# A change to a kernel

A Trainium2 kernel in raw Bass. Each change is traced through the code before it is run; then its result is given, and at the end why.

## The inputs

From the reference program:

~~~python
kernel_name = 'mk_recurrent_d2_jaxref_r4_bf0de0'
~~~

The reference program's inputs, by name, type and shape:

~~~text
L0_attn_x: float32 [4, 2048, 256]
L0_attn_Wqkv: float32 [768, 256]
L0_attn_Wout: float32 [256, 256]
L0_ffn_weight_fp8: float32 [256, 256]
L0_ffn_bias: float32 [256]
L0_ffn_input_scale: float32 [1]
L0_ffn_weight_scale: float32 [1]
L1_attn_wq: float32 [256, 256]
L1_attn_bq: float32 [256]
L1_attn_wk: float32 [256, 256]
L1_attn_bk: float32 [256]
L1_attn_wv: float32 [256, 256]
L1_attn_bv: float32 [256]
L1_attn_wo: float32 [256, 256]
L1_attn_bo: float32 [256]
L1_ffn_wg: float32 [256, 8]
L1_ffn_w1: float32 [8, 256, 1024]
L1_ffn_b1: float32 [8, 1024]
L1_ffn_w2: float32 [8, 1024, 256]
L1_ffn_b2: float32 [8, 256]
~~~

## The kernel

This version passes the check below. Parts that the changes do not touch are left out, as marked.

~~~python
from contextlib import ExitStack
import numpy as np
import concourse.bass as bass
from concourse import mybir
ALU = mybir.AluOpType
ACT = mybir.ActivationFunctionType
AX = mybir.AxisListType.X
F32 = mybir.dt.float32
F32R = mybir.dt.float32r
BF16 = mybir.dt.bfloat16
F16 = mybir.dt.float16
F8 = mybir.dt.float8e4
I32 = mybir.dt.int32
U32 = mybir.dt.uint32
P = 128
B, M, D = 4, 2048, 256
T = B * M
H, HD = 16, 16
SEG, DIL, BLK = 512, 8, 64
NSEG = T // SEG
SPB = M // SEG
KN = SEG // DIL
NBLK = SEG // BLK
DC = D // P
TT = SEG // P
NT = T // P
E, TOPK, HID = 8, 2, 1024
CAP = TOPK * ((T + E - 1) // E)
# ... lines 29 to 33 left out
G = 4
NG = H // G
NGROUPS = B * NG
NQT = M // P
HW = 32
PIECE = 3
PART = 2
HALF = P // 2
PAIRS = G // 2
STACK = 3 * HD
ROWS = STACK + PART
Q_PARTS = (0, 0, 1)
K_PARTS = (0, 1, 0)
LIFT = 2.0 ** 15
# ... lines 48 to 51 left out
    def __init__(self, nc, ctx, prefix, counts, dma, bare=()):
# ... lines 53 to 63 left out
    def wait(self, e, name, n, j):
        e.wait_ge(self.sem[name], self.at(name, n, j))
    def done(self, ins, name):
        return ins.then_inc(self.sem[name], self.unit[name])
class Steps:
    def __init__(self, e, sem, base, ev=None):
        self.e, self.sem, self.base, self.n, self.ev = e, sem, base, 0, ev
        self.last, self.seen = None, {}
    def then(self, ins):
        self.n += 1
        self.last = self.sem, self.base + self.n
        return ins.then_inc(self.sem, 1)
    def mark(self, ins, name, step=None):
        key = name, self.at if step is None else step
        self.seen[key] = self.seen.get(key, 0) + 1
        self.last = self.ev.sem[name], self.ev.at(name, key[1], self.seen[key])
        return self.ev.done(ins, name)
    def step(self, n):
        self.at = n
    def settle(self, passed=None):
        self.e.wait_ge(*self.last)
        if passed is not None:
            self.e.sem_inc(passed, 1)
def layers_phase(nc, io, dram, keep):
    with ExitStack() as ctx:
        def sb(name, shape, dt=F32):
            return ctx.enter_context(nc.sbuf_tensor("a_" + name, shape, dt))
        def ps(name, shape, dt=F32):
            return ctx.enter_context(nc.psum_tensor("a_" + name, shape, dt))
        ident = sb("ident", [P, P])
        headmask = sb("headmask", [P, H // DC])
        rope = sb("rope", [P, 2, M])
# ... lines 96 to 139 left out
        xn1 = sb("xn1", [P, TT, D])
        x1h = sb("x1h", [P, DC, SEG], F32R)
        x1l = sb("x1l", [P, DC, SEG], F32R)
        wqk1h = sb("wqk1h", [P, DC, 4 * P], F32R)
        wqk1l = sb("wqk1l", [P, DC, 4 * P], F32R)
        wvg1h = sb("wvg1h", [P, DC, D + E], F32R)
        wvg1l = sb("wvg1l", [P, DC, D + E], F32R)
        qk = sb("qk", [P, 2, 2, SEG])
        rot = sb("rot", [P, 2, 2, SEG])
        prod = sb("prod", [P, 2, SEG])
        prod1 = sb("prod1", [P, 2, SEG])
        part = [sb(f"part{i}", [P, 2, 2, SEG], F16) for i in range(PART)]
# ... lines 152 to 161 left out
        v32 = sb("v32", [P, TT, H, HW])
        logit = sb("logit", [P, TT, E])
        tb = ps("tb", [P, DC, SEG])
        pb = ps("pb", [P, 2, SEG])
        kv = ps("kv", [P, SEG])
        sc = ps("sc", [P, 2, SEG])
# ... lines 168 to 179 stand in the diff
        consts = ctx.enter_context(nc.semaphore("a_consts"))
        ready = ctx.enter_context(nc.semaphore("a_ready"))
        passed = ctx.enter_context(nc.semaphore("a_passed"))
        dve_step = ctx.enter_context(nc.semaphore("a_dve_step"))
        setup_step = ctx.enter_context(nc.semaphore("a_setup_step"))
        bounds = ctx.enter_context(nc.semaphore("a_bounds"))
        summed = ctx.enter_context(nc.semaphore("a_summed"))
        widest = ctx.enter_context(nc.semaphore("a_widest"))
        scaled = ctx.enter_context(nc.semaphore("a_scaled"))
        high1 = ctx.enter_context(nc.semaphore("a_high1"))
        low1 = ctx.enter_context(nc.semaphore("a_low1"))
        NCONST = 13
        pool_step = ctx.enter_context(nc.semaphore("a_pool_step"))
        def rotary(c):
            return [rope[:, i, c * SEG:(c + 1) * SEG].unsqueeze(1).to_broadcast([P, 2, SEG]) for i in range(2)]
        with nc.Block() as block:
            @block.sync
            def _(sp):
# ... lines 198 to 212 left out
                for out, in_ in loads:
                    sp.dma_start(out, in_).then_inc(consts, 16)
                def load(m):
                    b, c = m // SPB, m % SPB
                    src = io["x"][b, c * SEG:(c + 1) * SEG, :]
                    ev.done(sp.dma_start(x[:, m % 2], src.rearrange("(t p) d -> p t d", p=P)), f"x_in{m % 2}")
# ... lines 219 to 221 left out
                def store_parts(n):
                    b, c = n // SPB, n % SPB
                    for i in range(PART):
                        ev.wait(sp, f"p{i + 1}", n, i + 1)
                        for m in range(2):
                            for f in range(2):
                                dst = dram["qk"][m, i, b * H:(b + 1) * H, f, :, c * SEG:(c + 1) * SEG]
                                ev.done(sp.dma_start(dst, part[i][:, m, f, :]), "qk_out")
                def store_values(n):
                    b, c = n // SPB, n % SPB
                    ev.wait(sp, "vjc", n, 4)
                    for hg in range(NG):
                        dst = dram["v"][b * NG + hg, c * SEG:(c + 1) * SEG, :]
                        ev.done(sp.dma_start(dst.rearrange("(t p) w -> p t w", p=P),
                                             v32[:, :, hg * G:(hg + 1) * G, :].rearrange("p t h w -> p t (h w)")),
                                "v_out")
                    ev.wait(sp, "lc", n, 4)
                    ev.done(sp.dma_start(dram["logits"][:, n * TT:(n + 1) * TT, :], logit[:]), "l_out")
                load(0)
                load(1)
                for m in range(NSEG):
                    if m >= 1:
                        store_tokens(dram["xn1"], xn1, m - 1, "xn1")
                    if m >= 2:
                        store_parts(m - 2)
                    store_tokens(dram["x1"], x1, m, "x1")
                    if m + 2 < NSEG:
                        load(m + 2)
                    if m >= 1:
# ... lines 251 to 258 stand in the diff
            def _(pool):
                def inverse_root(st, n, i, var, rs, normed):
                    ev.wait(pool, var, n, 1)
                    ev.wait(pool, normed, n, 0)
                    st.step(n)
# ... lines 264 to 276 left out
                def rotate(st, n):
                    st.step(n)
                    cos, sin = rotary(n % SPB)
                    ev.wait(pool, "pjc", n, 4)
                    ev.wait(pool, "p2", n, 0)
                    if n + 2 < NSEG:
                        ev.wait(pool, "quant", n + 2, 1)
                    st.then(pool.tensor_tensor(rot[:, :, 1, :], qk[:, :, 0, :], sin, ALU.mult))
                    st.then(pool.tensor_tensor(prod1[:], qk[:, :, 1, :], cos, ALU.mult))
                    st.settle()
                    st.mark(pool.tensor_tensor(rot[:, :, 1, :], rot[:, :, 1, :], prod1[:], ALU.add), "rot1")
                def rest(st, n):
                    st.step(n)
                    ev.wait(pool, "p1", n, 1)
                    ev.wait(pool, "qk_out", n, 0)
                    st.mark(pool.tensor_tensor(part[1][:, :, 1, :], rot[:, :, 1, :], part[0][:, :, 1, :], ALU.subtract), "p2")
                def find_bounds():
                    pool.memset(onesc[:], 1.0).then_inc(bounds, 1)
                    pool.wait_ge(consts, 16 * NCONST)
# ... lines 296 to 299 left out
                    pool.sem_inc(passed, 1)
                    pool.tensor_scalar(norms[:], norms[:], float(D), 0.0, ALU.mult, ALU.add).then_inc(bounds, 1)
                    pool.wait_ge(bounds, 4)
                    pool.tensor_tensor(norms[:], norms[:], bias2[:], ALU.add).then_inc(bounds, 1)
                    pool.wait_ge(bounds, 5)
                    pool.tensor_tensor(bound[:], norms[:, ::2], norms[:, 1::2], ALU.add).then_inc(bounds, 1)
# ... lines 306 to 308 left out
                for m in range(NSEG):
                    if m >= 2:
                        rotate(st, m - 2)
                    if m + 1 < NSEG:
                        inverse_root(st, m + 1, 0, "var", "rstd", "xn")
                    if m >= 2:
                        rest(st, m - 2)
# ... lines 316 to 323 stand in the diff
                def sum_squares():
                    pe.wait_ge(bounds, 2)
                    pe.sem_inc(passed, 1)
                    squares = ez[:].rearrange("p t d -> p (t d)").rearrange("p (k n) -> p k n", k=DC)
                    for j in range(4):
                        for k in range(DC):
                            last = pe.matmul(ob[:, j:j + 1], squares[:, k, j * P:(j + 1) * P], onesc[:, 0:1],
# ... lines 331 to 333 left out
                    pe.sem_inc(passed, 1)
                    pe.transpose(ob[0:2, P:2 * P], bound[:], ident[:]).then_inc(summed, 1)
                def spread_bounds():
                    pe.wait_ge(widest, 2)
                    pe.matmul(ob[:, 3 * P:3 * P + 2], onesc[0:2, :], spread[:], start=True, stop=True).then_inc(summed, 1)
                sum_squares()
                pe.wait_ge(ready, 1)
# ... lines 341 to 362 left out
                def queries(m, f):
                    if m >= 2:
                        ev.wait(pe, "pjc", m - 2, 3 + f)
# ... lines 366 to 395 left out
                def turn(m, g):
                    ev.wait(pe, "oc", m, g + 1)
# ... lines 398 to 412 left out
                def turn_heads(m):
                    ev.wait(pe, "norm", m, 4)
                    ev.wait(pe, "tr1l", m, 0)
# ... lines 416 to 424 left out
                def turn_second(n):
                    ev.wait(pe, "xn1", n, 1)
                    turn_tokens(xn1, "tr1")
                def project1(n, j):
# ... lines 429 to 432 left out
                    if j == 0:
                        ev.wait(pe, "tr1l", n, DC)
                    if j >= 2:
                        ev.wait(pe, "pjc", n, j - 1)
                    elif n + 1 < NSEG:
                        ev.wait(pe, "ffc", n + 1, j + 1)
                    else:
                        ev.wait(pe, "pjc", n - 1, 3 + j)
                    cols = slice(j * P, (j + 1) * P)
                    for k in range(DC):
                        pe.matmul(pb[:, j % 2, :], wqk1h[:, k, cols], x1h[:, k, :], start=(k == 0), stop=False)
                        pe.matmul(pb[:, j % 2, :], wqk1h[:, k, cols], x1l[:, k, :], start=False, stop=False)
                        last = pe.matmul(pb[:, j % 2, :], wqk1l[:, k, cols], x1h[:, k, :], start=False, stop=(k == DC - 1))
                    ev.done(last, "pj")
# ... lines 447 to 453 stand in the diff
                        ev.wait(pe, "oc", n + 1, 4)
                    else:
                        ev.wait(pe, "vjc", n, 0)
# ... lines 457 to 465 stand in the diff
                for f in range(DC):
                    queries(0, f)
                for m in range(NSEG):
                    n, more = m - 1, m + 1 < NSEG
# ... lines 470 to 509 left out
            def _(act):
                act.wait_ge(consts, 16 * NCONST)
                act.wait_ge(summed, 1)
                act.activation(norms[:], ob[:, 0:4], ACT.Copy).then_inc(summed, 1)
                act.wait_ge(ready, 1)
# ... lines 515 to 526 left out
                def second_normed(n):
                    ev.wait(act, "xn1_out", n, 0)
                    ev.wait(act, "tr1", n, 0)
# ... lines 530 to 534 left out
                def second_turned(n):
                    ev.wait(act, "tr1", n, 1)
                    ev.wait(act, "vj", n, 0)
                    copy_turned(x1h, "tr1c")
                def high_weights():
                    act.wait_ge(scaled, 1)
                    act.activation(wqk1h[:], wqk1[:], ACT.Copy).then_inc(high1, 1)
                    act.activation(wvg1h[:], wvg1[:], ACT.Copy).then_inc(high1, 1)
                def projected(n, j):
                    if n < 0:
                        return
                    ev.wait(act, "pj", n, j + 1)
                    if j == 0:
                        ev.wait(act, "rot", n, 0)
                        ev.wait(act, "rot1", n, 0)
                    ev.done(act.activation(qk[:, j // 2, j % 2, :], pb[:, j % 2, :], ACT.Identity,
                                           bias=bqk1[:, j:j + 1]), "pjc")
                def part0(n):
                    ev.wait(act, "rot", n, 1)
                    ev.wait(act, "rot1", n, 1)
                    ev.wait(act, "qk_out", n, 0)
                    ev.done(act.activation(part[0][:], rot[:], ACT.Copy), "p1")
                def logits(n, t):
                    if n < 0:
                        return
                    ev.wait(act, "vj", n, t + 1)
# ... lines 561 to 567 stand in the diff
                    ev.wait(act, "clip", m, 0)
                    copy_turned(xnT, "trc")
                def squared(m):
                    ev.wait(act, "clip", m, 1)
                    ev.wait(act, "quant", m, 0)
# ... lines 573 to 598 left out
                for m in range(NSEG):
# ... lines 600 to 636 left out
                        widened(m + 1, 1)
                    logits(n, 3)
                n = NSEG - 1
                second_normed(n)
                second_turned(n)
# ... lines 642 to 650 stand in the diff
                setup = Steps(dve, setup_step, 0)
                dve.wait_ge(consts, 16 * NCONST)
                setup.then(dve.tensor_scalar(wf[:], wf[:], w_scale[:, 0:1], None, ALU.mult))
                setup.settle()
                setup.then(dve.tensor_copy(wf_piece[0][:], wf[:]))
                setup.settle()
                setup.then(dve.tensor_tensor(wf_rest[:], wf[:], wf_piece[0][:], ALU.subtract))
# ... lines 658 to 672 left out
                dve.tensor_reduce(largest[:], ob[0:2, P:2 * P], AX, ALU.max).then_inc(widest, 1)
                dve.wait_ge(widest, 1)
                dve.tensor_scalar(spread[:], ident[0:2, 0:2], largest[:, 0:1], None, ALU.mult).then_inc(widest, 1)
                dve.sem_inc(ready, 1)
                def scale_weights():
                    n = [2]
                    def then(ins):
                        n[0] += 1
                        ins.then_inc(widest, 1)
                        dve.wait_ge(widest, n[0])
# ... lines 683 to 696 left out
                    dve.sem_inc(scaled, 1)
# ... lines 698 to 761 left out
                def residual(st, m, half):
# ... lines 763 to 775 left out
                    ev.wait(dve, "xn1", m, 0)
                    st.mark(dve.tensor_tensor(x1[:], x[:, m % 2], ez[:], ALU.add), "x1", m)
                def low_tokens(st, n):
                    for k in range(DC):
                        ev.wait(dve, "tr1c", n, k + 1)
                        st.mark(dve.tensor_tensor(x1l[:, k, :], tb[:, k, :], x1h[:, k, :].bitcast(F32), ALU.subtract), "tr1l", n)
                def low_weights():
                    dve.wait_ge(high1, 2)
                    dve.tensor_tensor(wqk1l[:], wqk1[:], wqk1h[:].bitcast(F32), ALU.subtract).then_inc(low1, 1)
                    dve.tensor_tensor(wvg1l[:], wvg1[:], wvg1h[:].bitcast(F32), ALU.subtract).then_inc(low1, 1)
                def rotate(st, n, half):
                    cos, sin = rotary(n % SPB)
                    if half == 0:
                        ev.wait(dve, "pjc", n, 4)
                        ev.wait(dve, "p1", n, 0)
                        st.then(dve.tensor_tensor(rot[:, :, 0, :], qk[:, :, 0, :], cos, ALU.mult))
                        st.then(dve.tensor_tensor(prod[:], qk[:, :, 1, :], sin, ALU.mult))
                    else:
                        st.settle()
                        st.mark(dve.tensor_tensor(rot[:, :, 0, :], rot[:, :, 0, :], prod[:], ALU.subtract), "rot", n)
                def rest(st, n):
                    ev.wait(dve, "p1", n, 1)
                    ev.wait(dve, "qk_out", n, 0)
                    st.mark(dve.tensor_tensor(part[1][:, :, 0, :], rot[:, :, 0, :], part[0][:, :, 0, :], ALU.subtract), "p2", n)
                def values1(st, n, t):
                    if n < 0:
                        return
                    ev.wait(dve, "vj", n, t + 1)
# ... lines 804 to 810 stand in the diff
                    ev.wait(dve, "rstd", m, 0)
                    find_norm(st, x[:, m % 2], 0, m, "var")
                def second_norm(st, m):
                    st.settle()
                    ev.wait(dve, "rstd1", m, 0)
                    find_norm(st, x1, 1, m, "var1")
# ... lines 817 to 821 left out
                for m in range(NSEG):
# ... lines 823 to 850 left out
                    if n >= 0:
                        rotate(st, n, 0)
                    values1(st, n, 3)
                    if n >= 0:
                        rotate(st, n, 1)
                    else:
                        low_weights()
# ... lines 858 to 868 stand in the diff
            return ctx.enter_context(nc.sbuf_tensor("r_" + name, shape, dt))
        def sem(name):
            return ctx.enter_context(nc.semaphore("r_" + name))
        KT = TOPK * NT
        before = sb("before", [P, P], BF16)
        ones = sb("ones", [P, P], BF16)
        onesf = sb("onesf", [P, KT])
        expert = sb("expert", [P, E])
        spill = sb("spill", [P, TOPK, NT])
        unfilled = sb("unfilled", [P, P], I32)
        logit = sb("logit", [P, NT, E])
        score = sb("score", [P, NT, E])
        rest = sb("rest", [P, NT, E])
# ... lines 882 to 889 left out
        place = sb("place", [P, KT, E])
        loc = sb("loc", [P, KT])
        valid = sb("valid", [P, KT])
        slotf = sb("slotf", [P, KT])
        destf = sb("destf", [P, KT])
        loads, zeroed, shifted, weights, hots, prefix, step = map(
            sem, ("loads", "zeroed", "shifted", "weights", "hots", "prefix", "step"))
# ... lines 897 to 905 stand in the diff
            sp.dma_start(dram["table"][0:NSLOT, :].rearrange("(p f) o -> p (f o)", p=P), unfilled[:]).then_inc(table_zero, 16)
        def wait_placed(pool):
            pool.wait_ge(table_zero, 16)
            pool.wait_ge(placed, 1)
        def prefix_sums(pe):
            pe.wait_ge(hots, 1)
            for out, w in ((inside, before), (totals, ones)):
# ... lines 913 to 916 left out
        def weigh(act):
            act.wait_ge(shifted, 1)
            act.activation(score[:], logit[:], ACT.Exp).then_inc(weights, 1)
# ... lines 920 to 922 left out
        def choose(dve):
            def then(ins):
                steps[0] += 1
                ins.then_inc(step, 1)
                dve.wait_ge(step, steps[0])
# ... lines 928 to 931 left out
            dve.tensor_copy(unfilled[:], flat(spill)).then_inc(zeroed, 1)
            then(dve.tensor_reduce(total[:], logit[:], AX, ALU.max))
            dve.tensor_tensor(logit[:], logit[:], wide(total[:]), ALU.subtract).then_inc(shifted, 1)
# ... lines 935 to 955 left out
            def then(ins):
                steps[0] += 1
                ins.then_inc(step, 1)
                dve.wait_ge(step, steps[0])
# ... lines 960 to 974 left out
            then(dve.tensor_copy(flat(keep["mark"]), destf[:]))
# ... lines 976 to 980 left out
        self.load, self.zero_table, self.wait_placed, self.prefix_sums, self.weigh = (
            load, zero_table, wait_placed, prefix_sums, weigh)
        self.choose, self.find_places = choose, find_places
class FirstLoads:
    def __init__(self, nc, ctx, io, dram):
        def sb(name, shape, dt=F32):
            return ctx.enter_context(nc.sbuf_tensor("e_" + name, shape, dt))
        HC = HID // P
        self.ident = sb("ident", [P, P])
# ... lines 990 to 999 left out
        self.consts = ctx.enter_context(nc.semaphore("e_consts"))
        self.io, self.dram = io, dram
# ... lines 1002 to 1025 left out
class LastLoads:
    HELD = 2
    SLOTS = HELD + 4
    def __init__(self, nc, ctx, io, dram, soon):
        def sb(name, shape, dt=F32):
            return ctx.enter_context(nc.sbuf_tensor("f_" + name, shape, dt))
        self.ident = soon.ident
# ... lines 1033 to 1041 left out
        self.consts = ctx.enter_context(nc.semaphore("f_consts"))
        self.io, self.dram = io, dram
    def load(self, sp, n):
        for name, dst in (("y", self.y), ("x1", self.x1)):
            k = n % self.SLOTS
            src = self.dram[name][n * SEG:(n + 1) * SEG, :].rearrange("(t p) d -> p t d", p=P)
            self.into.done(sp.dma_start(dst[k], src), f"{name}{k}")
    def load_first(self, sp):
        for dst, src in ((self.wo[:], self.io["wo1T"].rearrange("(k p) n -> p k n", p=P)),
                         (self.bo[:], self.io["bo1"].partition_broadcast(P))):
# ... lines 1052 to 1057 left out
def attend_phase(nc, io, dram, keep, soon):
    with ExitStack() as ctx:
        def sb(name, shape, dt=F32):
            return ctx.enter_context(nc.sbuf_tensor("at_" + name, shape, dt))
        def ps(name, shape, dt=F32):
            return ctx.enter_context(nc.psum_tensor("at_" + name, shape, dt))
        NBUF, NE, NST, NP1 = 3, 4 * G, 3, 2
        QROWS = G * NQT
        ident = sb("ident", [P, P])
        identb = sb("identb", [P, P], BF16)
        key_mask = sb("key_mask", [P, 2, P], BF16)
        query_mask = sb("query_mask", [P, 2, P], BF16)
        qs = sb("qs", [P, NBUF, PAIRS, M], F16)
        ks = sb("ks", [P, NBUF, PAIRS, M], F16)
# ... lines 1072 to 1082 left out
        p1 = ps("p1", [P, NP1, 2, SEG])
        so = ps("so", [P, NST + 1, SEG])
        ob = so[:, NST, :]
        lift = ex[0:PART, 0:PAIRS * M // (2 * SEG), :].bitcast(F16)
        route = Route(nc, ctx, io, dram, keep, so[:, 0:2, :].rearrange("p a q -> p (a q)"),
                      so[:, 2:4, :].rearrange("p a q -> p (a q)"))
        steps = []
        for qc in range(SPB):
            first = TT * qc
# ... lines 1092 to 1161 left out
        ev = Events(nc, ctx, "at", counts, {"m_in", "y_out0", "y_out1"})
        for i in range(NBUF):
            ev.unit[f"in{i}"] = 16 * NLOAD
        consts = ctx.enter_context(nc.semaphore("at_consts"))
        ready = ctx.enter_context(nc.semaphore("at_ready"))
        passed = ctx.enter_context(nc.semaphore("at_passed"))
        setup = ctx.enter_context(nc.semaphore("at_setup"))
# ... lines 1169 to 1193 stand in the diff
                            for s, i in enumerate(parts):
                                at = a * HALF + s * HD
                                heads = dram["qk"][m, i].rearrange("(g p a) f j t -> g p a (f j) t", p=PAIRS, a=2)
                                src = heads[g, :, a].rearrange("o p r t -> r (o p) t")
                                sp.dma_start(rows[at:at + HD, r], src).then_inc(ev.sem[f"in{r}"], 16)
                    for f in range(2):
                        src = dram["v"][g, f * (M // 2):(f + 1) * (M // 2), :].rearrange("o (t p) w -> p (o t) w", p=P)
                        sp.dma_start(vs[:, r, f * (NQT // 2):(f + 1) * (NQT // 2)], src).then_inc(ev.sem[f"in{r}"], 16)
# ... lines 1202 to 1209 left out
                def output(g, qc):
                    ev.wait(sp, "mx", *outputs_at(g, qc))
                    b, hg = g // NG, g % NG
                    dst = dram["y"][b * M + qc * SEG:b * M + (qc + 1) * SEG, hg * G * HD:(hg + 1) * G * HD]
                    ev.done(sp.dma_start(dst.rearrange("(t p) d -> p t d", p=P), yout[:, qc % 2]), f"y_out{qc % 2}")
                def fill(g):
                    n = TOPK * T // NGROUPS
                    dst = dram["eo"][g * n:(g + 1) * n, :].rearrange("(p r) d -> p r d", p=P)
                    sp.dma_start(dst, empty[:].unsqueeze(1).to_broadcast([P, n // P, D])).then_inc(filled, 16)
                def group(g, r):
# ... lines 1220 to 1233 left out
                    output(g, 1)
                    maxima(r, 3, g, LEAD + turned_at(items, 0, 3))
                    if more:
                        maxima((r + 1) % NBUF, 0, g, LEAD + turned_at(items, 1, 0))
# ... lines 1238 to 1246 stand in the diff
                    group(g, g % NBUF)
                output(NGROUPS - 1, 3)
                sp.wait_ge(filled, 16 * NGROUPS)
                for k in range(2):
# ... lines 1251 to 1256 stand in the diff
                    pool.tensor_copy(idx[:], keep["dest"][:, :, bass.ds(i, 1)].rearrange("p k o -> p (k o)")).then_inc(scat_copy, 1)
                    pool.tensor_copy(tok[:], keep["mark"][:, :, bass.ds(i, 1)].rearrange("p k o -> p (k o)")).then_inc(scat_copy, 1)
                    pool.wait_ge(scat_copy, 2 * i + 2)
                    pool.sem_inc(passed, 1)
# ... lines 1261 to 1265 left out
                with pool.Fori(1, NT) as i:
                    pool.wait_ge(scattered, 16 * TOPK * i)
                    pool.sem_inc(passed, 1)
# ... lines 1269 to 1274 left out
            def _(pe):
                pe.wait_ge(consts, 16 * NCONST)
                pe.wait_ge(ready, 1)
                def add_mask(out, mask, a, half, last):
                    rows = slice(a * HALF, (a + 1) * HALF)
                    return pe.matmul(out[:, half * HALF:(half + 1) * HALF], mask[rows, half, :], identb[rows, rows],
                                     start=False, stop=last)
                def open_rows(r, use, it, n, items, k, e):
# ... lines 1283 to 1286 left out
                    if ahead == 1 and e == 0 and items[k] == quarter(1, 0)[0]:
                        ev.wait(pe, f"in{(r + 1) % NBUF}", use, 1)
                    a = 1 - e
                    rows = slice(a * HALF, a * HALF + STACK)
# ... lines 1291 to 1302 left out
                def open_keys(g, r, s, h, i, first):
# ... lines 1304 to 1310 left out
                    rows = slice(a * HALF, a * HALF + ROWS)
# ... lines 1312 to 1317 left out
                    return [("st", so[:, v % NST, at:at + P], query_mask, a, i == len(tiles) - 1)]
# ... lines 1319 to 1365 left out
                def values(g, r, x, i):
                    qc = steps[x][0]
                    if i == 0:
                        ev.wait(pe, "ex", g, G * x + G)
                        if x in starts:
                            ev.wait(pe, "oc", g, qc)
# ... lines 1372 to 1385 left out
                def group(g, r, use, first, more):
                    items = run if more else tail
                    for s in range(NS):
                        if s in starts:
                            ev.wait(pe, "m_in", g, G * PART * (steps[s][0] + 1))
                        for p in range(PAIRS):
                            half_step(g, r, use, s, p, first, items, due(2 * s + p, more))
                            behind(g, r, 2 * s + p, first)
                route.prefix_sums(pe)
# ... lines 1395 to 1400 stand in the diff
                        values(NGROUPS - 1, (NGROUPS - 1) % NBUF, *x)
                turn_outputs(NGROUPS - 1, LEAD, tail, len(tail))
            @block.scalar
            def _(act):
                act.wait_ge(ready, 1)
                route.weigh(act)
# ... lines 1407 to 1412 left out
                def group(g, r, use, first, more):
                    for s in range(NS):
# ... lines 1415 to 1423 left out
                        if s == 0 and not first:
                            out_copy(g - 1, SPB - 1)
                groups(act, group)
                out_copy(NGROUPS - 1, SPB - 1)
# ... lines 1428 to 1438 stand in the diff
                        dve.memset(rden[:, qc % 2, 0, 0:1], 1.0).then_inc(ev.sem["mx"], 1)
                        return
                    turned = outputs.rearrange("p (t h w) -> p t h w", t=TT, w=HW)
                    ev.wait(dve, f"y_out{qc % 2}", g - back, qc // 2)
                    ev.done(dve.reciprocal(rden[:, qc % 2], turned[:, :, :, HD]), "rden")
# ... lines 1444 to 1447 left out
                def stream_item(g, it, n, items, k):
# ... lines 1449 to 1451 left out
                    if item[0] == "c":
# ... lines 1453 to 1458 left out
                        if closes(items, k):
                            ev.wait(dve, "mx", it, at + 1)
                            rows = slice(qc * TT * G, (qc + 1) * TT * G)
# ... lines 1462 to 1464 left out
                    else:
                        _, ahead, qc = item
                        src = p1[0:QROWS, at % NP1, 0, 0:P]
                        ev.wait(dve, "m_in", g + ahead, G * PART * qc)
                        ev.done(dve.tensor_scalar(mT[:, 0], src, 1.0 / LIFT, None, ALU.mult), "mstep")
                        ev.wait(dve, "mstep", g + ahead, qc + 1)
                        dve.scalar_tensor_tensor(out=mT[:, 1], in0=src, scalar=1.0 / LIFT, in1=mT[:, 0],
                                                 op0=ALU.mult, op1=ALU.subtract).then_inc(ev.sem["mx"], 1)
# ... lines 1473 to 1487 left out
def experts_phase(nc, io, dram, soon, last):
    with ExitStack() as ctx:
        def sb(name, shape, dt=F32):
            return ctx.enter_context(nc.sbuf_tensor("e_" + name, shape, dt))
        def ps(name, shape, dt=F32):
            return ctx.enter_context(nc.psum_tensor("e_" + name, shape, dt))
        HC = HID // P
        NCH = CAP // SEG
        NH = 4
        ident, b1, b2, w1, w2 = soon.ident, soon.b1, soon.b2, soon.w1, soon.w2
# ... lines 1498 to 1512 left out
        ob = ps("ob", [P, 2, SEG])
        TURN = 2 * NCH
        NTURN = E // 2
        counts = dict(tr=1, xh=DC, xl=DC, h=HC, hh=HC, hraw=HC, hl=HC, o=TT, oc=TT)
        ev = Events(nc, ctx, "e", counts, set())
        pev, xev, consts = soon.pev, soon.xev, soon.consts
        ready = ctx.enter_context(nc.semaphore("e_ready"))
        passed = ctx.enter_context(nc.semaphore("e_passed"))
# ... lines 1521 to 1526 left out
        with nc.Block() as block:
            @block.sync
            def _(sp):
                def turn(i):
                    for u in range(2):
                        xev.wait(sp, "wl", 2 * i + u, 2)
                        sp.sem_inc(passed, 1)
                        soon.load_weights(sp, i + 1, u)
                    for u in range(2):
                        for k in range(2):
                            pev.wait(sp, f"out{k}", i * (TURN // 2) + (u + 1) * NCH // 2, 0)
                        sp.sem_inc(passed, 1)
# ... lines 1539 to 1542 left out
                xev.wait(sp, "wl", E - 1, 2)
                last.load_others(sp)
                for k in range(2):
                    sp.wait_ge(pev.sem[f"out{k}"], 16 * (E * NCH // 2 * TT))
            @block.gpsimd
            def _(pool):
                pool.wait_ge(ready, 1)
                def gather(i, u, q):
                    n = i * TURN + u * NCH + q
                    if q == 0:
                        xev.wait(pool, "named", 2 * i + u, 1)
                    if not isinstance(n, int) or n >= 2:
# ... lines 1555 to 1564 stand in the diff
                            in_=og[:, q % 2, t, :], in_offset=None), f"out{q % 2}")
                LATE = 3
                def turn(i, first):
                    for c in range(TURN):
                        if not first or c >= 2:
                            gather(i, c // NCH, c % NCH)
                        if not first or c >= LATE:
                            d = (c - LATE) % TURN
                            send(i * TURN + c - LATE, d // NCH, d % NCH)
                turn(0, True)
# ... lines 1575 to 1581 stand in the diff
                pe.wait_ge(ready, 1)
                def turn_tokens(i, c):
                    n = i * TURN + c
                    pev.wait(pe, f"g{c % 2}", i * (TURN // 2) + c // 2, TT)
                    ev.wait(pe, "xl", n, 0)
# ... lines 1587 to 1596 left out
                def turn(i, more):
                    for c in range(TURN):
# ... lines 1599 to 1614 left out
                        for t in range(TT):
                            ev.wait(pe, "oc", n, max(t - 1, 0))
                            rows = slice(t * P, (t + 1) * P)
# ... lines 1618 to 1629 left out
            def _(act):
                act.wait_ge(consts, 48)
                act.wait_ge(ready, 1)
# ... lines 1633 to 1715 left out
                            ev.done(dve.tensor_tensor(og[:, c % 2, t, :], ob[:, t % 2, 0:D], b2now[:, u], ALU.add), "oc")
# ... lines 1717 to 1723 left out
def combine_phase(nc, io, dram, keep, out, last):
    with ExitStack() as ctx:
        def sb(name, shape, dt=F32):
            return ctx.enter_context(nc.sbuf_tensor("f_" + name, shape, dt))
        def ps(name, shape, dt=F32):
            return ctx.enter_context(nc.psum_tensor("f_" + name, shape, dt))
        NIN = 4
        ident, wo, bo, y, x1 = last.ident, last.wo, last.bo, last.y, last.x1
# ... lines 1732 to 1734 left out
        rows = sb("rows", [P, NIN, TOPK, TT, D])
        yT = sb("yT", [P, DC, SEG])
        second = sb("second", [P, 2, TT, D])
# ... lines 1738 to 1741 left out
        sc = ps("sc", [P, 2, 2, SEG])
        ev = Events(nc, ctx, "f", dict(tr=1, trc=DC, so=1, second=1, z=TT, th=1, u=1, w=1, res=1), set())
        into, SLOTS = last.into, last.SLOTS
        from_rows = Events(nc, ctx, "fr", {f"rows{k}": TOPK for k in range(NIN)}, {f"rows{k}" for k in range(NIN)})
        done = Events(nc, ctx, "fo", dict(out0=1, out1=1), {"out0", "out1"})
        consts = last.consts
        ready = ctx.enter_context(nc.semaphore("f_ready"))
# ... lines 1749 to 1753 left out
        with nc.Block() as block:
            @block.sync
            def _(sp):
# ... lines 1757 to 1769 left out
                for k in range(2):
                    sp.wait_ge(done.sem[f"out{k}"], 16 * (NSEG // 2 + 1))
            @block.tensor
            def _(pe):
                pe.wait_ge(consts, 32)
                pe.wait_ge(ready, 1)
# ... lines 1776 to 1795 left out
            def _(act):
                act.wait_ge(ready, 1)
                def scale_second(n):
                    k = n % NIN
                    from_rows.wait(act, f"rows{k}", n // NIN, TOPK)
                    if n >= 2:
                        ev.wait(act, "z", n - 1, 0)
                    for t in range(TT):
                        at = n * TT + t
                        scaled = act.activation(second[:, n % 2, t], rows[:, k, 1, t], ACT.Copy, scale=keep["gate"][:, 1, at:at + 1])
                    ev.done(scaled, "second")
                def turned(n):
                    ev.wait(act, "tr", n, 1)
                    ev.wait(act, "so", n, 0)
                    for f in range(DC):
                        ev.done(act.activation(yT[:, f, :], tb[:, f, :], ACT.Copy), "trc")
                def half_tanh(n):
                    ev.wait(act, "z", n, TT)
# ... lines 1814 to 1822 stand in the diff
            @block.vector
            def _(dve):
                for one in (ev, from_rows, done):
                    one.start(dve)
                dve.sem_inc(ready, 1)
                steps = [0]
                def then(ins):
                    steps[0] += 1
                    ins.then_inc(picked, 1)
                    dve.wait_ge(picked, steps[0])
                then(dve.memset(pick[:], 0.0))
                then(dve.memset(bias[:], 0.0))
                dve.wait_ge(consts, 32)
# ... lines 1836 to 1842 left out
                dve.sem_inc(split, 1)
                def mix(n):
                    k = n % NIN
                    ev.wait(dve, "second", n, 1)
# ... lines 1847 to 1869 left out
def build(nc, io, out):
    with ExitStack() as ctx:
        dram = {name: nc.dram_tensor("s_" + name, shape, dt, kind="Internal").ap() for name, shape, dt in SCRATCH}
        keep = {name: ctx.enter_context(nc.sbuf_tensor("keep_" + name, shape, dt)) for name, shape, dt in (
# ... lines 1874 to 1881 left out
SCRATCH = [
# ... lines 1883 to 1886 left out
def constants():
# ... lines 1888 to 1892 left out
    return {
# ... lines 1894 to 1901 left out
        "c_expert": np.tile(np.arange(E, dtype=np.float32), (P, 1)),
# ... lines 1903 to 1922 left out
def kernel(**inputs):
# ... lines 1924 to 1927 left out
    io = {name: nc.dram_tensor(name, a.shape, mybir.dt.from_np(a.dtype), kind="ExternalInput").ap()
# ... lines 1929 to 1933 left out
~~~

## The check

Each version is built for the chip and then run in the instruction-level simulator with its race detector on. The run must end, and the outputs must be finite and agree with the reference within bounds. A version can fail by a data race, a semaphore race, a deadlock, NaN or inf, wrong values, a read of memory that it has not written, or a refusal by the build. The simulator fills memory that was never written with NaN and refuses most reads of bytes that still belong to an earlier tile. The race detector takes semaphore waits and drains, with what follows from them, as order. Queue order serves between TensorE's matmuls and transposes, except in the row-tile case below; on another engine it does not order a compute instruction's write after an earlier compute instruction's read, whatever the distance. It also counts as data races, when nothing orders them, two engines on one PSUM bank and 32-partition quadrant, reads included; two matmuls from different row tiles of one tiling mode into one bank and quadrant; and two Pool instructions in which different Q7 cores both read or both write the same 16 partitions, the cores being counted from each operand's start partition. A wait on an engine's compute instruction covers its earlier compute instructions. Most reads of SBUF or PSUM bytes last written under another tensor's name are refused, padding included.

## Change 1, to the kernel above

~~~diff
--- before.py
+++ after.py
@@ -168,12 +168,14 @@
         ob = ps("ob", [P, SEG])
         def banks(d):
             return sc if d % 2 == 0 else pb
+        def value_bank(n, t):
+            return (ob, kv, sc[:, 0, :], sc[:, 1, :])[t] if n + 1 == NSEG else ob
         NP0, ND0 = H // 2, H // 4
         counts = dict(
             var=1, rstd=1, xn=1, tr=1, trc=2, q=2, qc=2, kv=1, kvc=1, ff=2, ffc=2, quant=1, clip=1, round=2, wide=3,
             s=NP0, shift=ND0, wexp=ND0, pv=NP0, oc=4, ot=4, norm=4, ytr=1, ytc=2,
             so=2, sog=2, ez=2, gate=1, x1=1, x1_out=1,
-            var1=1, rstd1=1, xn1=1, xn1_out=1, tr1=1, tr1c=2, tr1l=2, pj=4, pjc=4, rot=1, rot1=1, p1=1, p2=2,
+            var1=1, rstd1=1, xn1=1, xn1_out=1, tr1=1, tr1c=2, tr1l=2, pj=4, pjc=4, rot=1, rot1=1, p1=1, p2=2, p3=1,
             qk_out=4 * PART, vj=4, vjc=4, lc=4, v_out=NG, l_out=1)
         counts.update(x_in0=1, x_in1=1)
         ev = Events(nc, ctx, "a", counts, {"x_in0", "x_in1", "x1_out", "xn1_out", "qk_out", "v_out", "l_out"})
@@ -251,8 +253,13 @@
                         store_values(m - 1)
                 store_tokens(dram["xn1"], xn1, NSEG - 1, "xn1")
                 store_parts(NSEG - 2)
-                store_values(NSEG - 1)
-                store_parts(NSEG - 1)
+                n = NSEG - 1
+                for i, m, ready_part in ((0, 0, ("p1", n, 1)), (1, 0, ("p2", n, 1)), (0, 1, ("p1", n, 2)), (1, 1, ("p3", 0, 1))):
+                    ev.wait(sp, *ready_part)
+                    for f in range(2):
+                        dst = dram["qk"][m, i, (B - 1) * H:B * H, f, :, (SPB - 1) * SEG:SPB * SEG]
+                        ev.done(sp.dma_start(dst, part[i][:, m, f, :]), "qk_out")
+                store_values(n)
                 for name in ("x1_out", "xn1_out", "qk_out", "v_out", "l_out"):
                     sp.wait_ge(ev.sem[name], 16 * (NSEG * counts[name] + 1))
             @block.gpsimd
@@ -316,8 +323,18 @@
                     inverse_root(st, m, 1, "var1", "rstd1", "xn1")
                 rotate(st, NSEG - 2)
                 rest(st, NSEG - 2)
-                rotate(st, NSEG - 1)
-                rest(st, NSEG - 1)
+                n = NSEG - 1
+                st.step(n)
+                cos, sin = [rope[:, i, (SPB - 1) * SEG:SPB * SEG] for i in range(2)]
+                ev.wait(pool, "pjc", n, 2)
+                ev.wait(pool, "p2", n, 0)
+                st.then(pool.tensor_tensor(rot[:, 0, 1, :], qk[:, 0, 0, :], sin, ALU.mult))
+                st.then(pool.tensor_tensor(prod1[:, 0], qk[:, 0, 1, :], cos, ALU.mult))
+                st.settle()
+                st.mark(pool.tensor_tensor(rot[:, 0, 1, :], rot[:, 0, 1, :], prod1[:, 0], ALU.add), "rot1")
+                ev.wait(pool, "p1", n, 1)
+                ev.wait(pool, "qk_out", n, 0)
+                st.mark(pool.tensor_tensor(part[1][:, 0], rot[:, 0], part[0][:, 0], ALU.subtract), "p2")
             @block.tensor
             def _(pe):
                 pe.wait_ge(consts, 16 * NCONST)
@@ -447,7 +464,10 @@
                 def values1(n, t):
                     if n < 0:
                         return
-                    if t >= 1:
+                    if n + 1 == NSEG and t >= 1:
+                        if t >= 2:
+                            ev.wait(pe, "sog", n, 2)
+                    elif t >= 1:
                         ev.wait(pe, "vjc", n, t)
                         ev.wait(pe, "lc", n, t)
                     elif n + 1 < NSEG:
@@ -457,9 +477,9 @@
                         ev.wait(pe, "lc", n, 0)
                     rows = slice(t * P, (t + 1) * P)
                     for k in range(DC):
-                        pe.matmul(ob[:, 0:D + E], x1h[:, k, rows], wvg1h[:, k, :], start=(k == 0), stop=False)
-                        pe.matmul(ob[:, 0:D + E], x1h[:, k, rows], wvg1l[:, k, :], start=False, stop=False)
-                        last = pe.matmul(ob[:, 0:D + E], x1l[:, k, rows], wvg1h[:, k, :], start=False, stop=(k == DC - 1))
+                        pe.matmul(value_bank(n, t)[:, 0:D + E], x1h[:, k, rows], wvg1h[:, k, :], start=(k == 0), stop=False)
+                        pe.matmul(value_bank(n, t)[:, 0:D + E], x1h[:, k, rows], wvg1l[:, k, :], start=False, stop=False)
+                        last = pe.matmul(value_bank(n, t)[:, 0:D + E], x1l[:, k, rows], wvg1h[:, k, :], start=False, stop=(k == DC - 1))
                     ev.done(last, "vj")
                 turn_first(0)
                 keys(0)
@@ -561,7 +581,7 @@
                     if t == 0:
                         ev.wait(act, "l_out", n, 0)
                     ev.wait(act, "vjc", n, t + 1)
-                    ev.done(act.activation(logit[:, t, :], ob[:, D:D + E], ACT.Copy), "lc")
+                    ev.done(act.activation(logit[:, t, :], value_bank(n, t)[:, D:D + E], ACT.Copy), "lc")
                 def first_turned(m):
                     ev.wait(act, "tr", m, 1)
                     ev.wait(act, "kv", m, 0)
@@ -642,9 +662,13 @@
                 part0(n - 1)
                 for j in range(4):
                     projected(n, j)
+                ev.wait(act, "rot1", n, 1)
+                ev.wait(act, "qk_out", n, 0)
+                for m in range(2):
+                    ev.wait(act, "rot", n, m + 1)
+                    ev.done(act.activation(part[0][:, m], rot[:, m], ACT.Copy), "p1")
                 for t in range(TT):
                     logits(n, t)
-                part0(n)
             @block.vector
             def _(dve):
                 ev.start(dve)
@@ -804,7 +828,7 @@
                     if t == 0:
                         ev.wait(dve, "v_out", n, 0)
                     st.mark(dve.tensor_tensor(
-                        v32[:, t, :, 0:HD], ob[:, 0:D].rearrange("p (h d) -> p h d", d=HD),
+                        v32[:, t, :, 0:HD], value_bank(n, t)[:, 0:D].rearrange("p (h d) -> p h d", d=HD),
                         bv1[:].rearrange("p (h d) -> p h d", d=HD), ALU.add), "vjc", n)
                 def first_norm(st, m):
                     ev.wait(dve, f"x_in{m % 2}", m // 2, 1)
@@ -858,11 +882,30 @@
                 n = NSEG - 1
                 low_tokens(st, n)
                 rest(st, n - 1)
+                cos, sin = [rope[:, i, (SPB - 1) * SEG:SPB * SEG] for i in range(2)]
+                first, second = qk[:, :, 0, :], qk[:, :, 1, :]
+                ev.wait(dve, "p1", n, 0)
+                ev.wait(dve, "p2", n, 0)
+                ev.wait(dve, "pjc", n, 2)
+                st.then(dve.tensor_tensor(rot[:, 0, 0, :], first[:, 0], cos, ALU.mult))
+                st.then(dve.tensor_tensor(prod[:, 0], second[:, 0], sin, ALU.mult))
+                st.settle()
+                st.mark(dve.tensor_tensor(rot[:, 0, 0, :], rot[:, 0, 0, :], prod[:, 0], ALU.subtract), "rot", n)
+                ev.wait(dve, "pjc", n, 4)
+                st.then(dve.tensor_tensor(rot[:, 1, 0, :], first[:, 1], cos, ALU.mult))
+                st.then(dve.tensor_tensor(rot[:, 1, 1, :], first[:, 1], sin, ALU.mult))
+                st.then(dve.tensor_tensor(prod[:, 1], second[:, 1], sin, ALU.mult))
+                st.settle()
+                st.then(dve.tensor_tensor(rot[:, 1, 0, :], rot[:, 1, 0, :], prod[:, 1], ALU.subtract))
+                st.settle()
+                st.then(dve.tensor_tensor(prod[:, 1], second[:, 1], cos, ALU.mult))
+                st.settle()
+                st.mark(dve.tensor_tensor(rot[:, 1, 1, :], rot[:, 1, 1, :], prod[:, 1], ALU.add), "rot", n)
                 for t in range(TT):
                     values1(st, n, t)
-                for i in range(2):
-                    rotate(st, n, i)
-                rest(st, n)
+                ev.wait(dve, "p1", n, 2)
+                ev.wait(dve, "qk_out", n, 0)
+                st.mark(dve.tensor_tensor(part[1][:, 1], rot[:, 1], part[0][:, 1], ALU.subtract), "p3", 0)
 class Route:
     def __init__(self, nc, ctx, io, dram, keep, inside, totals):
         def sb(name, shape, dt=F32):
@@ -897,9 +940,8 @@
         table_zero = sem("table_zero")
         placed = sem("placed")
         def load(sp):
-            for out, in_ in ((before[:], io["c_before"]), (ones[:], io["c_ones"][:, 0:P]),
-                             (expert[:], io["c_expert"]), (spill[:], io["c_spill"]),
-                             (logit[:], dram["logits"])):
+            for out, in_ in ((logit[:], dram["logits"]), (spill[:], io["c_spill"]), (expert[:], io["c_expert"]),
+                             (before[:], io["c_before"]), (ones[:], io["c_ones"][:, 0:P])):
                 sp.dma_start(out, in_).then_inc(loads, 16)
         def zero_table(sp):
             sp.wait_ge(zeroed, 1)
@@ -1169,25 +1211,15 @@
         scat_copy = ctx.enter_context(nc.semaphore("at_scat_copy"))
         scattered = ctx.enter_context(nc.semaphore("at_scattered"))
         filled = ctx.enter_context(nc.semaphore("at_filled"))
-        NCONST = 2 + 4 + NBUF * PAIRS
+        lift_set = ctx.enter_context(nc.semaphore("at_lift_set"))
+        lifted = ctx.enter_context(nc.semaphore("at_lifted"))
+        NCONST = 2 + 4
         def groups(e, body):
             for g in range(NGROUPS):
                 body(g, g % NBUF, (g + 1) // NBUF, g == 0, g + 1 < NGROUPS)
         with nc.Block() as block:
             @block.sync
             def _(sp):
-                route.load(sp)
-                for out, in_ in ((ident[:], io["c_ident"]), (identb[:], io["c_identb"])):
-                    sp.dma_start(out, in_).then_inc(consts, 16)
-                for a in range(2):
-                    half = slice(a * HALF, (a + 1) * HALF)
-                    sp.dma_start(key_mask[half], io["c_mask_k"].rearrange("(f r) c -> r f c", r=HALF)).then_inc(consts, 16)
-                    sp.dma_start(query_mask[half], io["c_mask_q"].rearrange("(f r) c -> r f c", r=HALF)).then_inc(consts, 16)
-                sp.wait_ge(ready, 1)
-                for a in range(2):
-                    at = a * HALF + STACK
-                    for i in range(NBUF):
-                        sp.dma_start(ks[at:at + PART, i], lift).then_inc(consts, 16)
                 def load(g, r):
                     for m, rows, parts in ((0, qs, Q_PARTS), (1, ks, K_PARTS)):
                         for a in range(2):
@@ -1238,9 +1270,22 @@
                     output(g, 2)
                     if more:
                         maxima((r + 1) % NBUF, 1, g, LEAD + turned_at(items, 1, 1))
+                route.load(sp)
                 load(slice(0, 1), 0)
+                for out, in_ in ((ident[:], io["c_ident"]), (identb[:], io["c_identb"])):
+                    sp.dma_start(out, in_).then_inc(consts, 16)
+                for a in range(2):
+                    half = slice(a * HALF, (a + 1) * HALF)
+                    sp.dma_start(key_mask[half], io["c_mask_k"].rearrange("(f r) c -> r f c", r=HALF)).then_inc(consts, 16)
+                    sp.dma_start(query_mask[half], io["c_mask_q"].rearrange("(f r) c -> r f c", r=HALF)).then_inc(consts, 16)
+                sp.wait_ge(lift_set, 1)
+                for a in range(2):
+                    at = a * HALF + STACK
+                    for i in range(NBUF):
+                        sp.dma_start(ks[at:at + PART, i], lift).then_inc(lifted, 16)
+                route.zero_table(sp)
                 load(slice(1, 2), 1)
-                route.zero_table(sp)
+                sp.wait_ge(ready, 1)
                 for qc in range(2):
                     maxima(0, qc, 0, turned_at(lead, 0, qc))
                 for g in range(NGROUPS):
@@ -1251,6 +1296,7 @@
                     sp.wait_ge(ev.sem[f"y_out{k}"], 16 * (NGROUPS * SPB // 2 + 1))
             @block.gpsimd
             def _(pool):
+                pool.memset(lift, LIFT).then_inc(lift_set, 1)
                 pool.wait_ge(ready, 1)
                 route.wait_placed(pool)
                 def scatter(i):
@@ -1395,6 +1441,7 @@
                 ev.wait(pe, "in0", 0, 1)
                 for k in range(LEAD):
                     rows_alone(0, 0, 0, 0, 0, lead, k)
+                pe.wait_ge(lifted, 16 * 2 * NBUF)
                 groups(pe, group)
                 for x, at in places:
                     if at >= 2 * NS:
@@ -1428,11 +1475,10 @@
             @block.vector
             def _(dve):
                 ev.start(dve)
-                dve.memset(lift, LIFT).then_inc(setup, 1)
                 dve.memset(empty[:], 0.0).then_inc(setup, 1)
                 dve.memset(negmax[:], 0.0).then_inc(setup, 1)
                 dve.memset(best[:], LOWEST).then_inc(setup, 1)
-                dve.wait_ge(setup, 4)
+                dve.wait_ge(setup, 3)
                 dve.sem_inc(ready, 1)
                 def normalise(g, outputs, back, qc):
                     if back > g:
@@ -1555,10 +1601,13 @@
                         ev.wait(pool, "tr", n - 1, 0)
                     pool.sem_inc(passed, 1)
                     soon.gather(pool, u, q)
-                def send(n, u, q):
-                    ev.wait(pool, "oc", n, TT)
-                    pool.sem_inc(passed, 1)
+                def send(n, u, q, by_tile=False):
+                    if not by_tile:
+                        ev.wait(pool, "oc", n, TT)
+                        pool.sem_inc(passed, 1)
                     for t in range(TT):
+                        if by_tile:
+                            ev.wait(pool, "oc", n, t + 1)
                         c = q * TT + t
                         pev.done(pool.indirect_dma_start(
                             out=dram["eo"], out_offset=bass.IndirectOffsetOnAxis(ap=table[:, u, c:c + 1], axis=0),
@@ -1575,7 +1624,7 @@
                 with pool.Fori(1, NTURN) as i:
                     turn(i, False)
                 for c in range(TURN - LATE, TURN):
-                    send((NTURN - 1) * TURN + c, c // NCH, c % NCH)
+                    send((NTURN - 1) * TURN + c, c // NCH, c % NCH, True)
             @block.tensor
             def _(pe):
                 pe.wait_ge(consts, 48)
@@ -1814,9 +1863,10 @@
                     if n >= 2:
                         ev.wait(act, "res", n - 1, 0)
                     ev.done(act.activation(th[:, n % 2], z[:, n % 2], ACT.Tanh, scale=0.5), "th")
-                scale_second(0)
                 for n in range(NSEG):
                     turned(n)
+                    if n == 0:
+                        scale_second(0)
                     if n + 1 < NSEG:
                         scale_second(n + 1)
                     half_tanh(n)
~~~

### Trace

1. Hunks in order.
 - `value_bank` returns ob, kv, sc0, sc1 for t = 0..3 when n = 15, else ob. `p3=1` is a new event.
 - SP tail: segment 15's part stores are split by m and moved ahead of `store_values`.
 - Pool tail: rotates only m=0 and writes `part[1][:, 0]`.
 - PE `values1`: new waits and banks.
 - ACT `logits` and the split `part0`.
 - DVE `values1` bank, and a DVE tail that rotates m=0 half 0 and all of m=1, then marks p3.
 - Route loads are reordered.
 - Attend: semaphores `lift_set` and `lifted`, NCONST 12 to 6, SP start reordered, lift memset moved to Pool, PE waits `lifted`, DVE setup 4 to 3.
 - Experts `send(..., by_tile)`.
 - Combine: `scale_second(0)` comes after `turned(0)`.

2. PSUM banks for segment 15. tb 2, pb 2, kv 1, sc 2 and ob 1 make 8 banks. Each output is 264 fp32, under 512, and each bank has its own start flag.
 - t=0: falls to the else arm and waits `vjc` n,0 and `lc` n,0, so segment 14's readers of ob are done.
 - t=2,3: wait `sog` n,2.
 - t=1: has no wait of its own on kv. Are kv's old readers ordered? PE reached this point through `ev.wait(pe, "xn1", n, 1)` in `turn_second` and `tr1l`. xn1(15) follows x1(15), which follows the attention work of segment 15, including key and value results. `keys(m+1)` does not run for m=15. The exact kv users are in left-out lines, but those of segment 15's attention precede x1. Closed as far as printed.

3. Readers of the new banks. DVE waits `vj` n,t+1, then marks `vjc`. ACT waits `vj` and `vjc` n,t+1, so DVE and ACT never meet in one bank. PE writes each bank once, so dropping the vjc/lc waits for t≥1 exposes nothing. `sc[:, 0, :]` indexed again by columns is [P, 264].

4. Rotation, m=0. ACT writes `qk[:, j // 2, j % 2, :]`, so j=0,1 fill m=0, and `pjc` n,2 covers it on both Pool and DVE.
 - Pool writes `rot[:, 0, 1]` after `p2` n,0. That covers both rests of segment 14, which themselves came after `p1` of 14. ACT's old read of rot is therefore ordered.
 - prod1's old read precedes Pool's own p2.
 - `settle` orders the product before the add.
 - DVE writes `rot[:, 0, 0]` after p1 and p2 n,0. `prod[:, 0]` is read only after settle.

5. Rotation, m=1, all on DVE after `pjc` n,4. rot[1,0] = first·cos, rot[1,1] = first·sin, prod = second·sin; settle; rot[1,0] −= prod; settle. Then prod = second·cos; settle; rot[1,1] += prod. The rewrite of `prod[:, 1]` follows a settled read. Signs agree with the old code. The marks give rot n,1 and n,2, and `seen` counts 1 then 2.

6. Part copies. ACT waits `rot1` n,1, `qk_out` n,0 and `rot` n,m+1, then marks p1 twice.
 - Pool's subtraction reads `rot[:, 0]`, half of it written by DVE. `p1` n,1 carries ACT's wait on rot, so it is ordered.
 - DVE's last subtraction waits `p1` n,2 and writes `part[1][:, 1]`, disjoint from Pool's half.
 - Could `p2` n,1 be met by another increment? DVE adds none for 15, and Pool adds its own only after `p2` n,0. A single meaning.
 - p3 at (0,1) has one increment after start.
 - `p1` n,2 exceeds count 1, but no segment 16 exists.

7. SP tail. It makes 4 × 2 = 8 DMAs, equal to 4·PART, so the final qk_out wait holds. The slices (B−1)·H and (SPB−1)·SEG are b=3, c=3. Cycle check: ACT's wait `qk_out` n,0 needs `store_parts(14)`, issued before the new loop and behind the store of segment 15's `xn1`, which ACT marks before that wait. ACT gives p1 before logits, DVE gives both rots before values, and PE's values need neither. No cycle.

8. Route loads: the same five DMAs on one semaphore. The wait on `loads` is left out. Only a full count of 80 is safe in either order, and nothing printed contradicts it.

9. Attend start. SP now issues `load(slice(0, 1), 0)` before `ready`, hence unordered with `ev.start(dve)`, which touches the in0 semaphore. Does this make a semaphore race? The body of `start` is left out. The final waits of form `16 * (count + 1)` point to an added unit, not a clear. With unit 16·14 = 224, PE's `in0` 0,1 needs 448: the start's 224 plus all 14 DMAs (12 for q/k, 2 for v). No subset reaches it, and PE passed `ready` first. Addition commutes, so the wait has one meaning. A clear would break it, but nothing printed shows one.

10. Lift. Pool's memset increments lift_set; SP waits 1; 2·NBUF = 6 DMAs give 96 on `lifted`; PE waits 16·2·3 = 96 before `groups`.
 - Do the LEAD passes read the lift rows earlier? `open_rows` takes `a * HALF + STACK`, 48 rows, while lift sits at rows 48 and 49. `open_keys` uses ROWS = 50, inside the groups. Group loads write 3·16 = 48 rows, disjoint.
 - `lift` aliases ex. The first exponentials need scores that PE issues after `lifted`, so the DMA reads precede ACT's overwrite. Closed by `pe.wait_ge(lifted, 16 * 2 * NBUF)`.
 - consts: 2 + 4 DMAs, NCONST 6. DVE memsets: 3, wait 3. 32768 is finite in F16.

11. `zero_table` before `load(1)`: SP waits `zeroed`, which DVE's choose reaches from route loads already issued. `maxima` and `fill` still follow `ready`, so `empty` is written first.

12. Experts tail. With `by_tile` it waits `oc` n,t+1 ahead of DMA t, and DVE marks oc after each tile t of og. The offset table was already used for the gather, through `token`. Dropping `passed` removes only an increment; no wait on it is printed. The out counts are unchanged.

13. Combine. `turned(0)` waits `tr` 0,1, from PE's transpose of y, and `so` 0,0, the starting value. Neither needs `second`. `mix(0)` gets `second` afterwards. No cycle; second(0) and second(1) stay in order.

14. Weighing. No printed line shows a failure. The riskiest access is the unguarded kv write at t=1, closed by `ev.wait(pe, "xn1", n, 1)` as far as printed. Next is the in0 load before start, closed by the full count of 448, and the lift alias, closed by `lifted`. The forecast is that this version should pass, with the left-out `start` body and kv users as the remaining doubt.

Verdict before the run: it passes the check (chance of passing: 80 in 100).

### Result

The version passed the check. It also gave the right result on a Trainium2 chip.

## Why change 1 passed

A near version deadlocked:

~~~text
DeadlockException: Deadlock detected!
simulate(): machine quiescent with 5 timeline(s) still parked — deadlock:
  The program has branches, so an instruction said to be still to come may never run.
  Core 0: SP is stuck at I-410 (DMACopy, kernel.py:261): a_p3 (Sem143) is 2 and must be >= 17. Everything found on this core that adds to it has run; DVE I-8287 (TensorTensor, kernel.py:908) is the last in program order.
[cut]
~~~

From that version to this one:

~~~diff
--- before.py
+++ after.py
@@ -255,6 +255,6 @@
                 store_parts(NSEG - 2)
                 n = NSEG - 1
-                for i, m, ready_part, j in ((0, 0, "p1", 1), (1, 0, "p2", 1), (0, 1, "p1", 2), (1, 1, "p3", 1)):
-                    ev.wait(sp, ready_part, n, j)
+                for i, m, ready_part in ((0, 0, ("p1", n, 1)), (1, 0, ("p2", n, 1)), (0, 1, ("p1", n, 2)), (1, 1, ("p3", 0, 1))):
+                    ev.wait(sp, *ready_part)
                     for f in range(2):
                         dst = dram["qk"][m, i, (B - 1) * H:B * H, f, :, (SPB - 1) * SEG:SPB * SEG]
@@ -906,5 +906,5 @@
                 ev.wait(dve, "p1", n, 2)
                 ev.wait(dve, "qk_out", n, 0)
-                st.mark(dve.tensor_tensor(part[1][:, 1], rot[:, 1], part[0][:, 1], ALU.subtract), "p3", n)
+                st.mark(dve.tensor_tensor(part[1][:, 1], rot[:, 1], part[0][:, 1], ALU.subtract), "p3", 0)
 class Route:
     def __init__(self, nc, ctx, io, dram, keep, inside, totals):
~~~

The easiest place to break is the new event `p3`, which exists only for segment 15. The counts give `p3=1`. SP waits with `("p3", 0, 1)`, and DVE signals once with `st.mark(..., "p3", 0)`.

The rule comes from the message together with the code. A wait at (n, j) on an event that `start` raises, such as `p3`, asks for one starting unit plus n times the count plus j, all in units. The body of `at` is left out, but the message fits this: in the near version SP waited at (15, 1), which is 1 + 15 + 1 = 17. The semaphore stood at 2, the start's unit plus one increment, and "Everything found on this core that adds to it has run". With step 0 the wait asks for 1 + 0 + 1 = 2, which DVE's single increment meets.

The near version's DVE mark used `n` too, but `mark` still adds one unit whatever step it is given. Its step only sets what a later `settle` would wait for, so the SP wait alone explains the stall. `p1` and `rot` can use `n` because segments 0 to 14 already incremented them.

The reused banks hold as well: `vj` and `vjc` separate PE, DVE and ACT, and t = 2, 3 wait `sog` n,2.

The trace in hindsight. The forecast was right. Step 6 decided it: "p3 at (0,1) has one increment after start", recounted as 1 + 0 + 1 = 2. Step 2 rests on left-out lines for kv's old readers, and it lists `sog` for the sc banks without naming their old readers. Step 9 rests on the unprinted `start`, and its 224 and 448 on the unprinted NLOAD. Step 8 rests on the unprinted `loads` wait. The near version's value of 2 supports step 9's reading that `start` adds a unit. The simulator pass settles the kv, sc and `loads` doubts for the check, and the chip run gave the right result.

To carry over. When a change adds an event that fires only for one late segment, compute the value its wait asks for from the step index and compare it with the increments that are really issued, the starting unit included.
